# Start-up reordering (weight loads, small-vector loads, constant memsets), one final-threshold copy removed, and a relaxed wait on the mixed-output buffer

A Trainium2 kernel in raw Bass, reviewed for correctness before it was run.

## The reference

~~~python
import numpy as np
import jax
import jax.numpy as jnp
def _softmax(x, axis=-1):
    return jax.nn.softmax(x, axis=axis)
def _gelu(x):
    return jax.nn.gelu(x, approximate=True)
def _silu(x):
    return jax.nn.silu(x)
def _sigmoid(x):
    return jax.nn.sigmoid(x)
def _layernorm(x, axis=-1, eps=1e-05):
    m = jnp.mean(x, axis=axis, keepdims=True)
    v = jnp.var(x, axis=axis, keepdims=True)
    return (x - m) / jnp.sqrt(v + eps)
def _scatter_add(tgt, idx, src, axis=0):
    return tgt.at[idx].add(src)
def _segment_sum(src, seg, n):
    return jax.ops.segment_sum(src, seg, n)
kernel_name = 'mk_flamingo_gated_d1_seqx_r4_973ce6'
def setup_inputs(seed: int=0):
    np.random.seed(seed)
    _w = jnp.asarray
    def _rec_inputs():
        import jax
        import jax.numpy as jnp
        _rk = jax.random.key(seed)
        x = -0.0002928 + 1 * jax.random.normal(jax.random.fold_in(_rk, 1), (32, 256, 256), jnp.float32)
        _lenS = 256 - jax.random.randint(jax.random.fold_in(_rk, 7), (32,), 0, max(1, 256 // 4) + 1, jnp.int32)
        _lenS2 = 256 - jax.random.randint(jax.random.fold_in(_rk, 8), (32,), 0, max(1, 256 // 4) + 1, jnp.int32)
        _ctx_1024P = jax.random.normal(jax.random.fold_in(_rk, 11), (32, 16, 256), jnp.float32)
        _ctx_1024c = jax.random.dirichlet(jax.random.fold_in(_rk, 511), 0.3 * jnp.ones((16,), jnp.float32), (32, 256))
        _ctx_1024t = jnp.einsum('bsk,bkd->bsd', _ctx_1024c, _ctx_1024P)
        _ctx_1024t = _ctx_1024t * jax.lax.rsqrt(jnp.mean(jnp.square(_ctx_1024t)) + 1e-12) * 0.953939
        ctx_1024 = -1.39393e-06 + 0.999914 * (_ctx_1024t + 0.3 * jax.random.normal(jax.random.fold_in(_rk, 611), (32, 256, 256), jnp.float32))
        _g = jax.random.normal(jax.random.fold_in(_rk, 9001), (2, 1), jnp.float32)
        _g = jnp.sign(_g) * jnp.maximum(jnp.abs(_g), 1.0) + (_g == 0) * 1.0
        g_xattn = _g[0]
        g_ffn = _g[1]
        return (x, ctx_1024, g_xattn, g_ffn)
    x, ctx_1024, g_xattn, g_ffn = _rec_inputs()
    def _L0_xattn_setup():
        import jax, jax.numpy as jnp
        import numpy as np
        import math
        NUM_HEADS = 16
        TOPK = 64
        EMBED = 256
        def _topk_attention(Q, K, V, topk):
            d = Q.shape[-1]
            scores = jnp.einsum('bhqd,bhkd->bhqk', Q, K) / jnp.sqrt(jnp.asarray(d, Q.dtype))
            topk_scores, topk_idx = jax.lax.top_k(scores, topk)
            probs = jax.nn.softmax(topk_scores, axis=-1)
            gather = jax.vmap(jax.vmap(lambda Vbh, idx: Vbh[idx]))
            sel = gather(V, topk_idx)
            return jnp.einsum('bhqk,bhqkd->bhqd', probs, sel)
        key = jax.random.key(seed)
        ks = jax.random.split(key, 11)
        b, s, e = (2, 512, EMBED)
        scale = 1.0 / math.sqrt(e)
        inp = {'q': jax.random.normal(ks[0], (b, s, e), dtype=jnp.float32), 'k': jax.random.normal(ks[1], (b, s, e), dtype=jnp.float32), 'v': jax.random.normal(ks[2], (b, s, e), dtype=jnp.float32), 'Wq': jax.random.normal(ks[3], (e, e), dtype=jnp.float32) * scale, 'bq': jnp.zeros((e,), dtype=jnp.float32), 'Wk': jax.random.normal(ks[4], (e, e), dtype=jnp.float32) * scale, 'bk': jnp.zeros((e,), dtype=jnp.float32), 'Wv': jax.random.normal(ks[5], (e, e), dtype=jnp.float32) * scale, 'bv': jnp.zeros((e,), dtype=jnp.float32), 'Wo': jax.random.normal(ks[6], (e, e), dtype=jnp.float32) * scale, 'bo': jnp.zeros((e,), dtype=jnp.float32)}
        return inp
    _L0_xattn_all = _L0_xattn_setup()
    _L0_xattn_in = {k: v for k, v in _L0_xattn_all.items() if k in ('Wq', 'bq', 'Wk', 'bk', 'Wv', 'bv', 'Wo', 'bo')}
    del _L0_xattn_all
    def _L0_ffn_setup():
        import jax, jax.numpy as jnp
        import numpy as np
        FEATURES = 256
        D_IN = 256
        def fp8_gemm_optimized(x, input_scale, kernel, kernel_scale):
            s_in = input_scale[0]
            s_k = kernel_scale[0]
            x_q = (x.astype(jnp.float32) / s_in).astype(jnp.float8_e4m3fn)
            k_q = (kernel.astype(jnp.float32) / s_k).astype(jnp.float8_e4m3fn)
            y = jnp.dot(x_q.astype(jnp.float32), k_q.astype(jnp.float32), preferred_element_type=jnp.float32)
            return y * (s_in * s_k)
        key = jax.random.key(seed)
        kx, kk, kb = jax.random.split(key, 3)
        x = jax.random.normal(kx, (4, 2048, D_IN), dtype=jnp.float32)
        limit = np.sqrt(6.0 / (D_IN + FEATURES)).astype(np.float32)
        kernel = jax.random.uniform(kk, (D_IN, FEATURES), dtype=jnp.float32, minval=-limit, maxval=limit).astype(jnp.bfloat16)
        input_scale = jnp.ones((1,), dtype=jnp.float32)
        kernel_scale = jnp.ones((1,), dtype=jnp.float32)
        bias = jnp.zeros((FEATURES,), dtype=jnp.bfloat16)
        return {'x': x, 'kernel': kernel, 'input_scale': input_scale, 'kernel_scale': kernel_scale, 'bias': bias}
    _L0_ffn_all = _L0_ffn_setup()
    _L0_ffn_in = {k: v for k, v in _L0_ffn_all.items() if k in ('kernel', 'input_scale', 'kernel_scale', 'bias')}
    del _L0_ffn_all
    return {'x': x, 'ctx_1024': ctx_1024, 'g_xattn': g_xattn, 'g_ffn': g_ffn, 'L0_xattn_Wq': _L0_xattn_in['Wq'], 'L0_xattn_bq': _L0_xattn_in['bq'], 'L0_xattn_Wk': _L0_xattn_in['Wk'], 'L0_xattn_bk': _L0_xattn_in['bk'], 'L0_xattn_Wv': _L0_xattn_in['Wv'], 'L0_xattn_bv': _L0_xattn_in['bv'], 'L0_xattn_Wo': _L0_xattn_in['Wo'], 'L0_xattn_bo': _L0_xattn_in['bo'], 'L0_ffn_kernel': _L0_ffn_in['kernel'], 'L0_ffn_input_scale': _L0_ffn_in['input_scale'], 'L0_ffn_kernel_scale': _L0_ffn_in['kernel_scale'], 'L0_ffn_bias': _L0_ffn_in['bias']}
def reference(x, ctx_1024, g_xattn, g_ffn, L0_xattn_Wq, L0_xattn_bq, L0_xattn_Wk, L0_xattn_bk, L0_xattn_Wv, L0_xattn_bv, L0_xattn_Wo, L0_xattn_bo, L0_ffn_kernel, L0_ffn_input_scale, L0_ffn_kernel_scale, L0_ffn_bias):
    import jax
    import jax.numpy as jnp
    def _L0_xattn_ref(q, k, v, Wq, bq, Wk, bk, Wv, bv, Wo, bo):
        import jax, jax.numpy as jnp
        import numpy as np
        import math
        NUM_HEADS = 16
        TOPK = 64
        EMBED = 256
        def _topk_attention(Q, K, V, topk):
            d = Q.shape[-1]
            scores = jnp.einsum('bhqd,bhkd->bhqk', Q, K) / jnp.sqrt(jnp.asarray(d, Q.dtype))
            topk_scores, topk_idx = jax.lax.top_k(scores, topk)
            probs = jax.nn.softmax(topk_scores, axis=-1)
            gather = jax.vmap(jax.vmap(lambda Vbh, idx: Vbh[idx]))
            sel = gather(V, topk_idx)
            return jnp.einsum('bhqk,bhqkd->bhqd', probs, sel)
        b, s, e = q.shape
        h = NUM_HEADS
        d = e // h
        Q = (q @ Wq.T + bq).reshape(b, h, s, d)
        K = (k @ Wk.T + bk).reshape(b, h, s, d)
        V = (v @ Wv.T + bv).reshape(b, h, s, d)
        attn = _topk_attention(Q, K, V, TOPK)
        out = attn.reshape(b, s, e)
        return out @ Wo.T + bo
    def _L0_ffn_ref(x, kernel, input_scale, kernel_scale, bias):
        import jax, jax.numpy as jnp
        import numpy as np
        FEATURES = 256
        D_IN = 256
        def fp8_gemm_optimized(x, input_scale, kernel, kernel_scale):
            s_in = input_scale[0]
            s_k = kernel_scale[0]
            x_q = (x.astype(jnp.float32) / s_in).astype(jnp.float8_e4m3fn)
            k_q = (kernel.astype(jnp.float32) / s_k).astype(jnp.float8_e4m3fn)
            y = jnp.dot(x_q.astype(jnp.float32), k_q.astype(jnp.float32), preferred_element_type=jnp.float32)
            return y * (s_in * s_k)
        dtype = jnp.bfloat16
        x = x.astype(dtype)
        orig_shape = x.shape
        x2 = x.reshape(-1, x.shape[-1])
        y = fp8_gemm_optimized(x2, input_scale, kernel, kernel_scale)
        y = y.astype(dtype) + bias
        return y.reshape(orig_shape[:-1] + (FEATURES,))
    x = x + jnp.tanh(g_xattn[0]) * _L0_xattn_ref(_layernorm(x, axis=-1), ctx_1024, ctx_1024, L0_xattn_Wq, L0_xattn_bq, L0_xattn_Wk, L0_xattn_bk, L0_xattn_Wv, L0_xattn_bv, L0_xattn_Wo, L0_xattn_bo)
    x = x + jnp.tanh(g_ffn[0]) * _L0_ffn_ref(_layernorm(x, axis=-1), L0_ffn_kernel, L0_ffn_input_scale, L0_ffn_kernel_scale, L0_ffn_bias)
    return x
_drawn_inputs = setup_inputs
def setup_inputs(seed=0):
    import zlib
    import numpy as np
    out = dict(_drawn_inputs(seed))
    spreads = {'L0_xattn_bq': (0.0, 0.1),
     'L0_xattn_bk': (0.0, 0.1),
     'L0_xattn_bv': (0.0, 0.1),
     'L0_xattn_bo': (0.0, 0.1),
     'L0_ffn_bias': (0.0, 0.1)}
    factors = {}
    for name, (base, spread) in spreads.items():
        noise = np.random.default_rng([zlib.crc32(name.encode()), seed]).standard_normal(out[name].shape)
        drawn = base * np.exp(spread * noise) if base else spread * noise
        out[name] = jnp.asarray(drawn.astype(out[name].dtype))
    for name, factor in factors.items():
        out[name] = (out[name] * factor).astype(out[name].dtype)
    return out
~~~

## The kernel before

This version passed the check below.

Parts that the change does not touch are left out, as marked.

~~~python
from contextlib import ExitStack
import concourse.bass as bass
from concourse import mybir
ALU = mybir.AluOpType
ACT = mybir.ActivationFunctionType
AX = mybir.AxisListType
BF16 = mybir.dt.bfloat16
F32 = mybir.dt.float32
I32 = mybir.dt.int32
P = 128
NB = 32
TOK = 256
E = 256
D = 16
NJ = E // D
EC = E // P
TT = TOK // P
TOPK = 64
GH = 8
GT = 2 * GH
RING = 4
OPS = 3
MASKS = 4
PARTS = 3
SPLITS = 96
EPS = 1e-5
BIG = 3.0e38
DROP = 2.0 ** 100
Q_LEVELS = (0, 0, 1, 1, 0, 2)
K_LEVELS = (0, 1, 0, 1, 2, 0)
ROUNDS = TOPK // 8
GUIDES = 3
AIM = 60.5
WINDOW = 8
START = 0.6745
SLOPE = 0.0123 / 2
ROOT_BITS = 532487669.0
APART = 2.0 ** -6
WIDE = ((0, 1, 2, 3), (6, 7, 8, 9), (12, 13, 14, 15))
NARROW = ((4, 5), (10, 11), ())
HEADS = ((0, 1, 2), (3, 4, 5), (6, 7))
QUARTER = 4
FINAL_BEFORE = (0, 13, 26)
FINAL = 44
PICKED = 41
FCS = 4
MIX_LAG = 3
QUAD = 4
PAIR = 2
JUNK = 4
THIRDS = ((0, 1, 2, 3, 4), (5, 6, 7, 8, 9), (10, 11, 12, 13, 14, 15))
def at(count):
    return max(count, 0) if isinstance(count, int) else count
def head_of(g, n):
    return 4 * (n % 4) + 2 * g + n // 4
# ... lines 56 to 61 left out
def build(nc, x, ctx_in, g_x, g_f, Wq, bq, Wk, bk, Wv, bv, Wo, bo, fk, s_in, s_k, fb, out):
    with ExitStack() as stack:
        def sb(name, shape, dt=F32):
            return stack.enter_context(nc.sbuf_tensor(name, shape, dt))
        def ps(name, shape, dt=F32):
            return stack.enter_context(nc.psum_tensor(name, shape, dt))
        def sem(name):
            return stack.enter_context(nc.semaphore(name))
# ... lines 70 to 137 left out
        y_sb = sb("y_sb", [P, TT, E])
        magic_sb = sb("magic_sb", [P, TT, E])
        ysum_sb = rest[:]
        set_sb = recT[:]
        yabs_sb = masked[:, 2:2 + TT, :]
        xq_sb = sb("xq_sb", [P, TT, E], BF16)
        xqT = sb("xqT", [P, EC, TOK], BF16)
        f_sb = sb("f_sb", [P, TT, E], BF16)
        fbias_sb = masked[:, 2, :].bitcast(BF16).rearrange("p (t e) -> p t e", e=E)
        w_raw = score_sb[:, RING - 1, 0:EC, :]
        wT = [sb(f"wT{k}", [P, EC, E]) for k in range(4)]
        b_col = sb("b_col", [P, 3, EC])
        bo_row = sb("bo_row", [P, E])
        fb_row = sb("fb_row", [P, E], BF16)
        fk_sb = f_sb
        kq_sb = sb("kq_sb", [P, EC, E], BF16)
        gates = sb("gates", [P, 2])
        tg = sb("tg", [P, 2])
        scl = sb("scl", [P, 2])
        rscl = sb("rscl", [P, 2])
        oscl = sb("oscl", [P, 1])
        half_c = sb("half_c", [P, TT])
        ident = sb("ident", [P, P])
        identb = sb("identb", [P, P], BF16)
        dropb = sb("dropb", [P, P], BF16)
# ... lines 163 to 169 left out
        ps_s = ps("ps_s", [P, 2, 512])
        ps_e = ps("ps_e", [P, 2, 512])
        ps_o = ps("ps_o", [P, 512])
        ps_a = ps("ps_a", [P, 512])
        ps_b = ps("ps_b", [P, 512])
        ps_x = ps("ps_x", [P, 512])
        ps_mom = ps_b[0:D, 0:2 * NJ]
        ps_xb = ps_x[:, 0:TOK].bitcast(BF16)
        s_carrier = sem("register_waits_carried")
        s_w = sem("weights_loaded")
        s_small = sem("small_loaded")
        s_wps = sem("weight_in_psum")
        s_wev = sem("weight_evacuated")
        s_id = sem("constants_ready")
        s_tanh = sem("tanh_done")
        s_init = sem("setup_steps")
        s_kq = sem("kernel_quantised")
        s_x = sem("x_loaded")
        s_ctx = sem("ctx_loaded")
# ... lines 189 to 269 left out
        QK_MOVES = len(Q_LEVELS) * 16
        O_MOVES = (EC + 1) * 16
        V_MOVES = NJ * 16
        M_MOVES = 4 * PARTS * 16
        q_scr = nc.dram_tensor("q_scr", (3, E, TOK), BF16).ap()
        k_scr = nc.dram_tensor("k_scr", (3, E, TOK), BF16).ap()
        v_scr = nc.dram_tensor("v_scr", (TOK, E), F32).ap()
        o_scr = nc.dram_tensor("o_scr", (2 * D, NJ, TOK), F32).ap()
        r_scr = nc.dram_tensor("r_scr", (NJ, TOK), F32).ap()
        CONSTANTS = 35 + OPS
# ... lines 280 to 295 left out
        def _(sp):
# ... lines 297 to 337 left out
            def move_maxima(b, u):
                sp.wait_ge(s_pk, 5 * b + 5)
                carry(sp)
                sp.wait_ge(s_T, at(16 * (b - OPS + 1)))
                carry(sp)
                for k in range(PARTS):
# ... lines 344 to 346 left out
            def move_out(b):
                sp.wait_ge(s_O, 4 * b + 4)
                carry(sp)
                sp.wait_ge(s_Om, at(O_MOVES * b))
                carry(sp)
                for c in range(4):
                    sp.dma_start(o_scr[:, :, 64 * c:64 * c + 64], o_sb[32 * c:32 * c + 32]).then_inc(s_od, 16)
                sp.wait_ge(s_op, at(b))
                carry(sp)
                sp.wait_ge(s_rec, at(b))
                carry(sp)
                sp.wait_ge(s_od, 64 * (b + 1))
                carry(sp)
                for c in range(EC):
                    sp.dma_start(attT[:, c, :],
                                 o_scr[0:D, 8 * c:8 * c + 8].rearrange("d j t -> j d t")).then_inc(s_Om, 16)
                sp.dma_start(den_sb[:], one_run(o_scr[D])).then_inc(s_Om, 16)
            def spread_reciprocals(b):
                sp.wait_ge(s_rec, b + 1)
# ... lines 366 to 373 left out
                for c in range(EC):
                    rows = r_scr[8 * c:8 * c + 8].rearrange("j (o t) -> j o t", o=1).to_broadcast([8, D, TOK])
                    sp.dma_start(recT[:, c, :], rows).then_inc(s_rb, 16)
            def store(b, p):
                sp.wait_ge(s_res, b + 1)
                carry(sp)
                sp.dma_start(one(out_dram, b), x_res[p][:]).then_inc(s_out, 16)
                sp.wait_ge(s_out, 16 * (b + 1))
                carry(sp)
            for k, w in enumerate((Wq, Wk, Wv, Wo)):
                sp.wait_ge(s_wps, at(k))
                sp.dma_start(w_raw, w.rearrange("(c p) i -> p c i", p=P)).then_inc(s_w, 16)
                if k == 0:
                    load_front(0)
            load_front(1)
            move_operands(0)
            move_values(0, 0)
            move_operands(1)
            load_front(2)
            def batch(b, p, u, has):
                if has(-2):
                    spread_reciprocals(b - 2)
                if has(3):
                    load_front(b + 3)
# ... lines 398 to 416 left out
        @block.gpsimd
        def _(pool):
            nc.gpsimd.memset(ident[:], 0.0).then_inc(s_id, 1)
            pool.wait_ge(s_id, 1)
            nc.gpsimd.affine_select(out=ident[:], in_=ident[:], compare_op=ALU.not_equal, fill=1.0, base=0,
                                    pattern=[[-1, P]], channel_multiplier=1).then_inc(s_id, 1)
            pool.wait_ge(s_id, 2)
            nc.gpsimd.tensor_copy(identb[:], ident[:]).then_inc(s_id, 1)
            nc.gpsimd.tensor_scalar(dropb[:], ident[:], -DROP, None, ALU.mult).then_inc(s_id, 1)
            for u in range(OPS):
                pool.wait_ge(s_id, 4 + u)
                nc.gpsimd.memset(ks[u][SPLITS:SPLITS + PARTS], -1.0).then_inc(s_id, 1)
            pool.wait_ge(s_id, 4 + OPS)
            for p in range(2):
                nc.gpsimd.memset(v_aug[p][:, :, D:2 * D], 1.0).then_inc(s_id, 1)
            nc.gpsimd.memset(half_c[:], -0.5).then_inc(s_id, 1)
            nc.gpsimd.memset(ones_c[:], 1.0).then_inc(s_id, 1)
            nc.gpsimd.memset(ones_r[:], 1.0).then_inc(s_id, 1)
            nc.gpsimd.memset(limits[:, 0:2, :], 0.0).then_inc(s_id, 1)
            nc.gpsimd.memset(limits[:, 2, :], (WINDOW - 1) ** 2 + 0.5).then_inc(s_id, 1)
            for t in range(GT):
                nc.gpsimd.memset(numbers[:, t:t + 1], float(t + 1)).then_inc(s_id, 1)
            for r in range(WINDOW):
                nc.gpsimd.memset(ranks[:, r:r + 1], float(TOPK - r)).then_inc(s_id, 1)
            with nc.allow_non_contiguous_dma(reason="small vectors"):
                for k, v in enumerate((bq, bk, bv)):
                    pool.dma_start(b_col[:, k, :], v.rearrange("(c p) -> p c", p=P)).then_inc(s_small, 16)
                pool.dma_start(bv_row[:], bv.rearrange("(o n) -> o n", o=1)).then_inc(s_small, 16)
                for dst, v in ((bo_row, bo), (fb_row, fb)):
                    pool.dma_start(dst[:], v.rearrange("(o n) -> o n", o=1).to_broadcast([P, E])).then_inc(s_small, 16)
                for k, v in enumerate((g_x, g_f)):
                    pool.dma_start(gates[:, k:k + 1], v.rearrange("(o n) -> o n", o=1).to_broadcast([P, 1])).then_inc(s_small, 16)
                for k, v in enumerate((s_in, s_k)):
                    pool.dma_start(scl[:, k:k + 1], v.rearrange("(o n) -> o n", o=1).to_broadcast([P, 1])).then_inc(s_small, 16)
                pool.dma_start(fk_sb[:], fk.rearrange("(c p) n -> p c n", p=P)).then_inc(s_small, 16)
            pool.wait_ge(s_id, CONSTANTS)
            def layernorm(b, k, src, dst):
                pool.wait_ge(s_mv[k], b + 1)
                carry(pool)
                nc.gpsimd.tensor_scalar(var[k][:], mv[k][:, :, 1], EPS, None, ALU.add).then_inc(s_ln[k], 1)
                pool.wait_ge(s_ln[k], 4 * b + 1)
                nc.gpsimd.tensor_tensor(rstd[k][:], var[k][:], half_c[:], ALU.pow).then_inc(s_ln[k], 1)
                pool.wait_ge(s_ln[k], 4 * b + 2)
                nc.gpsimd.tensor_tensor(nmr[k][:], mv[k][:, :, 0], rstd[k][:], ALU.mult).then_inc(s_ln[k], 1)
                pool.wait_ge(s_ln[k], 4 * b + 3)
# ... lines 462 to 498 left out
            def operands_by_head(b, u, k):
                pool.wait_ge((s_qm, s_km)[k], QK_MOVES * (b + 1))
                carry(pool)
                pool.wait_ge(s_T, at(16 * (b - OPS + 1)))
                carry(pool)
                for j in range(0, NJ, NJ // 4):
# ... lines 505 to 527 left out
            def normalise_attention(b, p):
# ... lines 529 to 532 left out
                pool.wait_ge(s_rb, 16 * EC * (b + 1))
                pool.wait_ge(s_Om, O_MOVES * (b + 1))
                nc.gpsimd.tensor_tensor(attT[:], attT[:], recT[:], ALU.mult).then_inc(s_norm, 1)
            def second_layernorm(b, p):
# ... lines 537 to 539 left out
            def round_tokens(b, squared):
                pool.wait_ge(s_mg, b + 1)
                pool.wait_ge(s_ks, squared)
                carry(pool)
                nc.gpsimd.tensor_tensor(ysum_sb, y_sb[:], magic_sb[:], ALU.add).then_inc(s_add, 1)
                pool.wait_ge(s_add, b + 1)
                pool.wait_ge(s_qt, at(b))
                nc.gpsimd.tensor_tensor(xq_sb[:], ysum_sb, magic_sb[:], ALU.subtract).then_inc(s_q, 1)
                pool.wait_ge(s_nan, 2 * b + 2)
                carry(pool)
                nc.gpsimd.tensor_scalar(nanrow[:], rowmax[:], 464.0, 3.0e38, ALU.is_gt, ALU.mult).then_inc(s_nn, 1)
                pool.wait_ge(s_nn, 3 * b + 1)
                carry(pool)
                nc.gpsimd.tensor_scalar(nanrow[:], nanrow[:], 3.0e38, None, ALU.mult).then_inc(s_nn, 1)
                pool.wait_ge(s_nn, 3 * b + 2)
                carry(pool)
                nc.gpsimd.tensor_tensor(rowmax[:], nanrow[:], nanrow[:], ALU.subtract).then_inc(s_nn, 1)
            front_layernorm(0)
            split_operands(0)
            front_layernorm(1)
            for k in range(2):
                operands_by_head(0, 0, k)
            split_operands(1)
            for k in range(2):
                operands_by_head(1, 1, k)
            front_layernorm(2)
            def batch(b, p, u, has):
                gather_maxima(b, p)
# ... lines 568 to 577 left out
                if has(2):
                    operands_by_head(b + 2, (u + 2) % OPS, 1)
                if has(3):
                    front_layernorm(b + 3)
            pool.wait_ge(s_init, 3)
            schedule(pool, batch)
            round_tokens(NB - 3, NB)
            for b in (NB - 2, NB - 1):
                normalise_attention(b, b % 2)
                second_layernorm(b, b % 2)
                round_tokens(b, NB)
        @block.tensor
        def _(pe):
            pe.wait_ge(s_id, CONSTANTS)
            for k in range(4):
                pe.wait_ge(s_w, 16 * (k + 1))
                pe.wait_ge(s_wev, at(k))
                for ic in range(EC):
                    for oc in range(EC):
                        ins = nc.tensor.transpose(ps_a[:, ic * E + oc * P:ic * E + oc * P + P],
                                                  w_raw[:, oc, ic * P:ic * P + P], ident[:])
                ins.then_inc(s_wps, 1)
            pe.wait_ge(s_wev, 4)
            def front_transposes(b, taken, estimated):
                pe.wait_ge(s_xn[0], b + 1)
                pe.wait_ge(s_mo, taken)
                pe.wait_ge(s_ge, estimated)
                pe.wait_ge(s_ctx, 16 * b + 16)
                pe.wait_ge(s_pv, at(b))
                pe.wait_ge(s_pe, at(2 * b))
                for dst, src in ((ps_a, xn_sb), (ps_b, ctx_sb)):
                    for c in range(EC):
                        for t in range(TT):
                            ins = nc.tensor.transpose(dst[:, c * TOK + t * P:c * TOK + t * P + P],
                                                      src[:, t, c * P:c * P + P], ident[:])
                ins.then_inc(s_ft, 1)
# ... lines 614 to 652 left out
            def scores(b, u, g, n):
                H = 16 * b + GH * g + n
# ... lines 655 to 664 left out
            def exponents(b, p, u, g, n):
                H = 16 * b + GH * g + n
# ... lines 667 to 679 left out
            def mix(b, p, u, g, pair):
                H = 16 * b + GH * g + PAIR * pair
# ... lines 682 to 721 left out
            def sum_unsure(i, updated, fed):
                pe.wait_ge(s_x1, at(updated))
                pe.wait_ge(s_f, at(fed))
                pe.wait_ge(s_flag, i + 1)
                nc.tensor.matmul(ps_x[0:1, 0:GT], ones_c[:], unsure_b[:], start=True, stop=True).then_inc(s_fsum, 1)
            for b in range(2):
                front_transposes(b, 0, 0)
                project(b, 0, 0)
                project(b, 1, 0)
                if b == 0:
                    project_values(0)
            pe.wait_ge(s_pd, 2)
            pe.wait_ge(s_pe, 4)
            key_moments(0)
            for g in range(2):
                for n in range(GH):
                    scores(0, 0, g, n)
                pe.wait_ge(s_mo, 1)
                gauss(0, 0, g, 4, 4)
            key_moments(1)
            def batch(b, p, u, has):
                for g in range(2):
                    mb, mp, mu, mg = (b - 1, 1 - p, (u - 1) % OPS, 1) if g == 0 else (b, p, u, 0)
                    mixes = g == 1 or has(-1)
                    def lagged(n):
# ... lines 747 to 790 left out
            LAST = (NB - 1) % OPS
# ... lines 792 to 808 left out
            for b in (NB - 2, NB - 1):
                if b == NB - 1:
                    out_project(b, 2 * NB)
                ffn_transposes(b, 2 * NB)
                ffn_matmul(b)
        @block.scalar
        def _(act):
            for k in range(4):
                act.wait_ge(s_wps, k + 1)
                nc.scalar.copy(wT[k][:].rearrange("p c e -> p (c e)"), ps_a[:]).then_inc(s_wev, 1)
            act.wait_ge(s_small, 16 * 11)
            nc.scalar.activation(tg[:], gates[:], ACT.Tanh).then_inc(s_tanh, 1)
            def evacuate_front(b):
                act.wait_ge(s_ft, b + 1)
                act.wait_ge(s_fp, at(2 * b))
                act.wait_ge(s_fv, at(b))
                nc.scalar.copy(xT[:].rearrange("p c t -> p (c t)"), ps_a[:]).then_inc(s_fe, 1)
                nc.scalar.copy(cT[:].rearrange("p c t -> p (c t)"), ps_b[:]).then_inc(s_fe, 1)
            def evacuate_projection(b, k):
                act.wait_ge(s_fp, 2 * b + k + 1)
# ... lines 829 to 836 left out
            def evacuate_values(b):
                act.wait_ge(s_fv, b + 1)
                act.wait_ge(s_vd, at(16 * b))
                nc.scalar.copy(proj[2][:].rearrange("p t e -> p (t e)"), ps_a[:]).then_inc(s_pv, 1)
            def guide_counts(i, slot, r, tiles):
                for t in tiles:
# ... lines 843 to 849 left out
            def evacuate_moments(b):
                act.wait_ge(s_mom, b + 1)
                act.wait_ge(s_W, at(b))
                nc.scalar.copy(key_stats[:], ps_mom).then_inc(s_mo, 1)
            def evacuate_gauss(i):
                act.wait_ge(s_gs, i + 1)
                act.wait_ge(s_st, at(3 * i))
                act.wait_ge(s_fin, at(FINAL * (i - 2)))
                both = ps_b[:, 0:(D + 1) * GT].rearrange("p (t d) -> p t d", d=D + 1)
                nc.scalar.activation(gauss_sq, both[:, :, 0:D], ACT.Square)
                nc.scalar.copy(gauss_mean[:], both[:, :, D]).then_inc(s_ge, 1)
            def final_counts(i, slot, r, counted):
                act.wait_ge(s_last, i + 1)
# ... lines 863 to 867 left out
            def masks_of(i, slot, n):
                H = GH * i + n
                act.wait_ge(s_sel, i + 1)
                act.wait_ge(s_T, at(H - MASKS + 1))
                for jh in range(2):
                    t = 2 * n + jh
                    ins = nc.scalar.activation(unfit[:, n % MASKS, jh, :], score_sb[:, slot, t, :], ACT.Relu, scale=-1.0,
                                               bias=thr[:, slot, t:t + 1])
                ins.then_inc(s_P, 1)
            def exps(i, n):
                H = GH * i + n
                act.wait_ge(s_T, H + 1)
                act.wait_ge(s_PV, at(H - QUAD + 1))
                nc.scalar.activation(pT_sb[:, n % QUAD, :], ps_e[:, n % 2, :], ACT.Exp).then_inc(s_PT, 1)
            def evacuate_mixed(b, g, half):
                if g == 0 and half == 0:
                    act.wait_ge(s_Om, at(O_MOVES * b))
                act.wait_ge(s_PV, 16 * b + 8 * g + 4 * half + 4)
                q = 2 * g + half
                nc.scalar.copy(o_sb[:, :, D * q:D * q + D],
                               ps_o[:, half * TOK:(half + 1) * TOK].rearrange("p (j t) -> p j t", t=D)).then_inc(s_O, 1)
            def evacuate_quantised(b):
                act.wait_ge(s_qt, b + 1)
                act.wait_ge(s_fm, at(b))
                nc.scalar.copy(xqT[:].rearrange("p c t -> p (c t)"), ps_xb).then_inc(s_qe, 1)
            def evacuate_ffn(b):
                act.wait_ge(s_fm, b + 1)
                act.wait_ge(s_fb, at(b))
                nc.scalar.activation(f_sb[:].rearrange("p t e -> p (t e)"), ps_x[:], ACT.Copy, scale=oscl[:]).then_inc(s_f, 1)
            act.wait_ge(s_init, 3)
            act.wait_ge(s_id, CONSTANTS)
            for b in range(2):
                evacuate_front(b)
                evacuate_projection(b, 0)
                evacuate_projection(b, 1)
                if b == 0:
                    evacuate_values(0)
            def batch(b, p, u, has):
                for g in range(2):
                    mb, mp, mu, mg = (b - 1, 1 - p, (u - 1) % OPS, 1) if g == 0 else (b, p, u, 0)
                    mixes = g == 1 or has(-1)
                    guided = g == 0 or has(1)
# ... lines 910 to 933 left out
                            evacuate_front(b + 2)
                        if has(2) and (g, r) == (0, 2):
                            evacuate_projection(b + 2, 0)
                        if has(2) and (g, r) == (1, 0):
                            evacuate_projection(b + 2, 1)
                        if has(-3) and (g, r) == (0, 1):
                            evacuate_quantised(b - 3)
                        if has(-3) and (g, r) == (0, 2):
                            evacuate_ffn(b - 3)
            evacuate_moments(0)
            for g in range(2):
                evacuate_gauss(g)
            for r in range(GUIDES):
                guide_counts(0, 0, r, range(GT))
            schedule(act, batch)
            for n in range(GH + MIX_LAG):
                if n < GH:
                    masks_of(2 * NB - 1, RING - 1, n)
                exps(2 * NB - 1 if n >= MIX_LAG else 2 * NB - 2, (n - MIX_LAG) % GH)
                if n == 0:
# ... lines 954 to 967 left out
        def _(dve):
# ... lines 969 to 972 left out
                dve.wait_ge(s_bn[k], at(TT * b + TT))
                carry(dve)
                for t in range(TT):
                    ins = nc.vector.bn_aggr(mv[k][:, t, :], stat6[k][:, t, :])
                ins.then_inc(s_mv[k], 1)
            def front_moments(b):
                dve.wait_ge(s_x, 16 * (b + 1))
                moments(b, 0, x_in)
            front_moments(0)
            dve.wait_ge(s_id, CONSTANTS)
            nc.vector.tensor_reduce(pick_dims[:], ident[:].rearrange("p (k d) -> p d k", d=D), AX.X, ALU.add).then_inc(s_pd, 1)
            dve.wait_ge(s_pd, 1)
            nc.vector.tensor_scalar(pick_dims[:], pick_dims[:], 1.0 / TOK, None, ALU.mult).then_inc(s_pd, 1)
            dve.wait_ge(s_small, 16 * 11)
            nc.vector.tensor_scalar(b_col[:, 0, :], b_col[:, 0, :], D ** -0.5, None, ALU.mult).then_inc(s_init, 1)
            nc.vector.tensor_tensor(oscl[:], scl[:, 0:1], scl[:, 1:2], ALU.mult).then_inc(s_init, 1)
            dve.wait_ge(s_tanh, 1)
            nc.vector.tensor_scalar(bo_row[:], bo_row[:], tg[:, 0:1], None, ALU.mult).then_inc(s_init, 1)
            nc.vector.reciprocal(rscl[:], scl[:]).then_inc(s_init, 1)
            dve.wait_ge(s_init, 4)
            def exponent(dst, src):
                return nc.vector.tensor_scalar(dst.bitcast(I32), src.bitcast(I32), 0x7F800000, None, ALU.bitwise_and)
            def magnitude(dst, src):
                return nc.vector.tensor_scalar(dst.bitcast(I32), src.bitcast(I32), 0x7FFFFFFF, None, ALU.bitwise_and)
            def magic(dst):
                return nc.vector.tensor_scalar(dst, dst, 2.0 ** -6, 1.5 * 2.0 ** 20, ALU.max, ALU.mult)
            def link(ins, value):
# ... lines 1000 to 1009 left out
            link(nc.vector.tensor_tensor(magic_sb[:], set_sb, set_sb, ALU.subtract), 13)
            nc.vector.tensor_tensor(kq_sb[:], y_sb[:], magic_sb[:], ALU.add).then_inc(s_kq, 1)
            dve.wait_ge(s_kq, 1)
            def copy_scores(i, slot, n, jh):
                H = GH * i + n
                if jh == 0:
                    dve.wait_ge(s_S, H + 1)
                    dve.wait_ge(s_P, at(H - RING * GH + 1))
                t = 2 * n + jh
                ins = nc.vector.tensor_scalar(score_sb[:, slot, t, :], ps_s[:, n % 2, jh * TOK:(jh + 1) * TOK], 0.0, None, ALU.add, ALU.max, accum_out=mx[:, slot, t:t + 1])
                if jh == 1:
                    ins.then_inc(s_copied, 1)
            def sum_keys(b):
# ... lines 1023 to 1025 left out
                nc.vector.tensor_reduce(key_sums[:, 1], rest[:].rearrange("p c (h t) -> p c h t", t=D), AX.X,
                                        ALU.add).then_inc(s_ks, 1)
            def root(dst, src):
                return nc.vector.tensor_scalar(dst.bitcast(I32), src.bitcast(I32), 0.5, ROOT_BITS, ALU.mult, ALU.add)
            def weigh_keys(b):
# ... lines 1031 to 1040 left out
                carry(dve)
                nc.vector.tensor_scalar(key_var[:], key_var[:], 0.0, None, ALU.max).then_inc(s_wd, 1)
                dve.wait_ge(s_wd, 4 * b + 3)
                carry(dve)
# ... lines 1045 to 1050 left out
            def start_thresholds(i, slot):
# ... lines 1052 to 1059 left out
                carry(dve)
                nc.vector.tensor_reduce(variance[:], gauss_sq, AX.X, ALU.add).then_inc(s_st, 1)
                dve.wait_ge(s_st, 3 * i + 1)
                carry(dve)
                root(sd[:], variance[:]).then_inc(s_st, 1)
                dve.wait_ge(s_st, 3 * i + 2)
                carry(dve)
                nc.vector.scalar_tensor_tensor(guess[slot % 2][:, 0, 0, :], sd[:], START, gauss_mean[:], ALU.mult, ALU.add).then_inc(s_st, 1)
                dve.wait_ge(s_st, 3 * i + 3)
                carry(dve)
                dve.sem_inc(s_thr, 1)
            def update_thresholds(i, slot, r):
# ... lines 1072 to 1075 left out
                nc.vector.tensor_scalar(off, count[slot % 2][:], -1.0, TOK - 2 * AIM + r * APART, ALU.mult,
                                        ALU.add).then_inc(s_upd, 1)
                yield
                dve.wait_ge(s_upd, 1)
# ... lines 1080 to 1090 left out
                if r == 0:
                    nc.vector.tensor_tensor(points[:, 1, 0, :], x, step[:], ALU.add).then_inc(s_thr, 1)
                    dve.sem_clear(s_upd)
                    return
                if r == 1:
                    nc.vector.tensor_scalar(across[:], product[:, 2, :], 0.0, None, ALU.is_lt)
                if r == 2:
                    nc.vector.tensor_tensor(flags[:], product[:], limits[:], ALU.is_lt).then_inc(s_upd, 1)
                    yield
                    dve.wait_ge(s_upd, 3)
                    nc.vector.copy_predicated(points[:, 0], flags[:, 1:2, :].to_broadcast([P, 2, GT]), points[:, 1])
                    nc.vector.tensor_tensor(across[:], flags[:, 0, :], flags[:, 1, :], ALU.max).then_inc(s_upd, 1)
                    yield
                    dve.wait_ge(s_upd, 4)
# ... lines 1105 to 1118 left out
                if r == 1:
                    nc.vector.tensor_tensor(points[:, 2, 0, :], x, step[:], ALU.add).then_inc(s_thr, 1)
                    dve.sem_clear(s_upd)
                    return
                dve.wait_ge(s_fc, at(FCS * i))
                carry(dve)
                dve.wait_ge(s_fin, at(FINAL * (i - 1) + PICKED))
                carry(dve)
                nc.vector.tensor_tensor(following[:, :, 0], x, step[:], ALU.add).then_inc(s_upd, 1)
                yield
                dve.wait_ge(s_upd, done + 4)
                nc.vector.copy_predicated(following[:, :, 0], flags[:, 2, :], x).then_inc(s_last, 1)
                dve.sem_clear(s_upd)
            def final_tiles(i, slot, r):
# ... lines 1133 to 1139 left out
                for k, t in enumerate(wide):
                    nc.vector.tensor_scalar(masked[:, k, :], score_sb[:, slot, t, :], following[:, t, 0:1], None,
                                            ALU.is_gt, ALU.add, accum_out=final_count[:, t:t + 1]).then_inc(s_fin, 1)
                yield
                dve.wait_ge(s_fin, base + QUARTER)
                scores = score_sb[:, slot, wide[0]:wide[0] + QUARTER, :]
                nc.vector.scalar_tensor_tensor(masked[:], masked[:], -BIG, scores,
                                               ALU.mult, ALU.add).then_inc(s_fin, 1)
                yield
                dve.wait_ge(s_fin, base + QUARTER + 1)
                carry(dve)
                for k, t in enumerate(wide):
                    nc.vector.max(following[:, t, 1:], masked[:, k, :]).then_inc(s_fin, 1)
                yield
                base += 2 * QUARTER + 1
                if narrow:
                    dve.wait_ge(s_fin, base)
                    carry(dve)
                    for k, t in enumerate(narrow):
                        nc.vector.scalar_tensor_tensor(masked[:, k, :], score_sb[:, slot, t, :], following[:, t, 0:1],
                                                       score_sb[:, slot, t, :], ALU.is_le, ALU.mult).then_inc(s_fin, 1)
                yield
                if narrow:
                    dve.wait_ge(s_fin, base + len(narrow))
                    carry(dve)
                    for k, t in enumerate(narrow):
                        nc.vector.max(following[:, t, 1:], masked[:, k, :]).then_inc(s_fin, 1)
            def final_thresholds(i, slot):
                base = FINAL * i + 35
# ... lines 1169 to 1172 left out
                carry(dve)
                nc.vector.tensor_scalar(by_scalar, by_scalar, -0.5, TOK / 2, ALU.mult, ALU.add).then_inc(s_fin, 1)
                nc.vector.tensor_tensor(s65[:], following[:, :, 1], following[:, :, 0], ALU.is_ge).then_inc(s_fin, 1)
                yield
                dve.wait_ge(s_fin, base + 2)
                carry(dve)
                nc.vector.scalar_tensor_tensor(s64[:], s65[:], 4.0 * TOK, final_count[:],
                                               ALU.mult, ALU.add).then_inc(s_fin, 1)
                counts = s64[:].rearrange("p (t o) -> p t o", o=1).to_broadcast([P, GT, WINDOW])
                places = ranks[:].rearrange("p (o r) -> p o r", o=1).to_broadcast([P, GT, WINDOW])
# ... lines 1183 to 1185 left out
                nc.vector.tensor_tensor(place[:], counts, places, ALU.is_equal).then_inc(s_fin, 1)
                yield
                dve.wait_ge(s_fin, base + 4)
                carry(dve)
                nc.vector.tensor_tensor(pick[:], place[:], following[:, :, 0:WINDOW], ALU.mult).then_inc(s_fin, 1)
                nc.vector.tensor_tensor(pick65[:], place[:], following[:, :, 1:1 + WINDOW], ALU.mult).then_inc(s_fin, 1)
                yield
                dve.wait_ge(s_fin, base + 6)
                carry(dve)
                nc.vector.tensor_reduce(s64[:], pick[:], AX.X, ALU.add).then_inc(s_fin, 1)
                nc.vector.tensor_reduce(s65[:], pick65[:], AX.X, ALU.add).then_inc(s_fin, 1)
                yield
                dve.wait_ge(s_fin, base + 8)
                carry(dve)
                nc.vector.tensor_copy(thr[:, slot, :], s64[:]).then_inc(s_fin, 1)
                nc.vector.scalar_tensor_tensor(unsure_b[:], s65[:], 0.0, s64[:], ALU.max, ALU.is_ge).then_inc(s_flag, 1)
            def select_tile(slot, t):
                s = score_sb[:, slot, bass.ds(t, 1), :].rearrange("p o k -> p (o k)")
                rest_of = work[:, 0, :]
                by_token = "p (j t) -> p t j"
                nc.vector.tensor_scalar(thr[:, slot, bass.ds(t, 1)], thr[:, slot, bass.ds(t, 1)], 0.0, -0.5,
                                        ALU.mult, ALU.add)
                nc.vector.tensor_copy(rest_of.rearrange("p (t j) -> p t j", t=D), s.rearrange(by_token, t=D)).then_inc(s_step, 1)
                for r in range(ROUNDS):
                    dve.wait_ge(s_step, 2 * r + 1)
                    nc.vector.max(max8[:], rest_of).then_inc(s_step, 1)
                    dve.wait_ge(s_step, 2 * r + 2)
                    nc.vector.match_replace(rest_of, max8[:], rest_of, -BIG).then_inc(s_step, 1)
# ... lines 1214 to 1255 left out
            def invert(b):
                dve.wait_ge(s_Om, O_MOVES * (b + 1))
                dve.wait_ge(s_rd, at(16 * b))
                nc.vector.reciprocal(rec_sb[:], den_sb[:]).then_inc(s_rec, 1)
# ... lines 1260 to 1268 left out
            def prepare_rounding(b, masked_free):
# ... lines 1270 to 1278 left out
                dve.wait_ge(s_nan, 2 * b + 1)
                nc.vector.tensor_reduce(rowmax[:], yabs_sb, AX.X, ALU.max).then_inc(s_nan, 1)
                dve.wait_ge(s_nan, 2 * b + 2)
            def finish(b, p, masked_free):
# ... lines 1283 to 1285 left out
                for t in range(TT):
                    ins = nc.vector.scalar_tensor_tensor(fbias_sb[:, t, :], f_sb[:, t, :], rowmax[:, t:t + 1], fb_row[:],
                                                         ALU.add, ALU.add)
                ins.then_inc(s_fb, 1)
                dve.wait_ge(s_fb, b + 1)
                nc.vector.scalar_tensor_tensor(x_res[p][:], fbias_sb, tg[:, 1:2], x_res[p][:],
                                               ALU.mult, ALU.add).then_inc(s_res, 1)
                dve.wait_ge(s_res, b + 1)
                carry(dve)
            front_moments(1)
            sum_keys(0)
            weigh_keys(0)
            for i in range(2):
                for n in range(GH):
                    copy_scores(i, i, n, 0)
                    copy_scores(i, i, n, 1)
                if i == 0:
                    start_thresholds(0, 0)
            for r in range(GUIDES):
# ... lines 1305 to 1311 left out
            def batch(b, p, u, has):
                for g in range(2):
# ... lines 1314 to 1319 left out
                    guided = g == 0 or has(1)
                    def copy(n, jh):
                        if has(1):
                            copy_scores(i + 2, fresh, n, jh)
# ... lines 1324 to 1372 left out
            settle(2 * NB - 1, RING - 1)
            dve.wait_ge(s_fin, FINAL * 2 * NB)
            prepare_rounding(NB - 3, FINAL * 2 * NB)
            invert(NB - 2)
# ... lines 1377 to 1384 left out
INS = ['x', 'ctx_1024', 'g_xattn', 'g_ffn', 'L0_xattn_Wq', 'L0_xattn_bq', 'L0_xattn_Wk', 'L0_xattn_bk', 'L0_xattn_Wv',
       'L0_xattn_bv', 'L0_xattn_Wo', 'L0_xattn_bo', 'L0_ffn_kernel', 'L0_ffn_input_scale', 'L0_ffn_kernel_scale',
       'L0_ffn_bias']
def kernel(**inputs):
# ... lines 1389 to 1394 left out
    for name in INS:
        a = _np.ascontiguousarray(inputs[name])
        arrays[f"in_{name}"] = a
        args.append(nc.dram_tensor(f"in_{name}", a.shape, _mybir.dt.from_np(a.dtype), kind="ExternalInput").ap())
    args.append(nc.dram_tensor("out_0", (NB, TOK, E), F32, kind="ExternalOutput").ap())
# ... lines 1400 to 1403 left out
~~~

## The change

The change shortens the kernel's prologue. The four weight matrices load at once into separate parts of a score slot and are transposed through two PSUM banks. The small vectors move to the SP queue, and constants not needed early are filled after the first layernorm. In the steady loop, the threshold reduce writes `thr` directly, which saves one copy and one `s_fin` step per half batch. ScalarE now reuses `o_sb` as soon as its stores have read it, rather than after the gather back from DRAM.

~~~diff
--- before.py
+++ after.py
@@ -40,9 +40,9 @@
 NARROW = ((4, 5), (10, 11), ())
 HEADS = ((0, 1, 2), (3, 4, 5), (6, 7))
 QUARTER = 4
 FINAL_BEFORE = (0, 13, 26)
-FINAL = 44
+FINAL = 43
 PICKED = 41
 FCS = 4
 MIX_LAG = 3
 QUAD = 4
@@ -143,9 +143,9 @@
         xq_sb = sb("xq_sb", [P, TT, E], BF16)
         xqT = sb("xqT", [P, EC, TOK], BF16)
         f_sb = sb("f_sb", [P, TT, E], BF16)
         fbias_sb = masked[:, 2, :].bitcast(BF16).rearrange("p (t e) -> p t e", e=E)
-        w_raw = score_sb[:, RING - 1, 0:EC, :]
+        w_raw = [score_sb[:, RING - 1, EC * k:EC * k + EC, :] for k in range(4)]
         wT = [sb(f"wT{k}", [P, EC, E]) for k in range(4)]
         b_col = sb("b_col", [P, 3, EC])
         bo_row = sb("bo_row", [P, E])
         fb_row = sb("fb_row", [P, E], BF16)
@@ -175,9 +175,9 @@
         ps_x = ps("ps_x", [P, 512])
         ps_mom = ps_b[0:D, 0:2 * NJ]
         ps_xb = ps_x[:, 0:TOK].bitcast(BF16)
         s_carrier = sem("register_waits_carried")
-        s_w = sem("weights_loaded")
+        s_w = [sem(f"weight_loaded{k}") for k in range(4)]
         s_small = sem("small_loaded")
         s_wps = sem("weight_in_psum")
         s_wev = sem("weight_evacuated")
         s_id = sem("constants_ready")
@@ -380,12 +380,22 @@
                 sp.dma_start(one(out_dram, b), x_res[p][:]).then_inc(s_out, 16)
                 sp.wait_ge(s_out, 16 * (b + 1))
                 carry(sp)
             for k, w in enumerate((Wq, Wk, Wv, Wo)):
-                sp.wait_ge(s_wps, at(k))
-                sp.dma_start(w_raw, w.rearrange("(c p) i -> p c i", p=P)).then_inc(s_w, 16)
+                sp.dma_start(w_raw[k], w.rearrange("(c p) i -> p c i", p=P)).then_inc(s_w[k], 16)
                 if k == 0:
                     load_front(0)
+            with nc.allow_non_contiguous_dma(reason="small vectors"):
+                for k, v in enumerate((bq, bk, bv)):
+                    sp.dma_start(b_col[:, k, :], v.rearrange("(c p) -> p c", p=P)).then_inc(s_small, 16)
+                sp.dma_start(bv_row[:], bv.rearrange("(o n) -> o n", o=1)).then_inc(s_small, 16)
+                for dst, v in ((bo_row, bo), (fb_row, fb)):
+                    sp.dma_start(dst[:], v.rearrange("(o n) -> o n", o=1).to_broadcast([P, E])).then_inc(s_small, 16)
+                for k, v in enumerate((g_x, g_f)):
+                    sp.dma_start(gates[:, k:k + 1], v.rearrange("(o n) -> o n", o=1).to_broadcast([P, 1])).then_inc(s_small, 16)
+                for k, v in enumerate((s_in, s_k)):
+                    sp.dma_start(scl[:, k:k + 1], v.rearrange("(o n) -> o n", o=1).to_broadcast([P, 1])).then_inc(s_small, 16)
+                sp.dma_start(fk_sb[:], fk.rearrange("(c p) n -> p c n", p=P)).then_inc(s_small, 16)
             load_front(1)
             move_operands(0)
             move_values(0, 0)
             move_operands(1)
@@ -422,35 +432,11 @@
                                     pattern=[[-1, P]], channel_multiplier=1).then_inc(s_id, 1)
             pool.wait_ge(s_id, 2)
             nc.gpsimd.tensor_copy(identb[:], ident[:]).then_inc(s_id, 1)
             nc.gpsimd.tensor_scalar(dropb[:], ident[:], -DROP, None, ALU.mult).then_inc(s_id, 1)
-            for u in range(OPS):
-                pool.wait_ge(s_id, 4 + u)
-                nc.gpsimd.memset(ks[u][SPLITS:SPLITS + PARTS], -1.0).then_inc(s_id, 1)
-            pool.wait_ge(s_id, 4 + OPS)
-            for p in range(2):
-                nc.gpsimd.memset(v_aug[p][:, :, D:2 * D], 1.0).then_inc(s_id, 1)
             nc.gpsimd.memset(half_c[:], -0.5).then_inc(s_id, 1)
-            nc.gpsimd.memset(ones_c[:], 1.0).then_inc(s_id, 1)
             nc.gpsimd.memset(ones_r[:], 1.0).then_inc(s_id, 1)
-            nc.gpsimd.memset(limits[:, 0:2, :], 0.0).then_inc(s_id, 1)
-            nc.gpsimd.memset(limits[:, 2, :], (WINDOW - 1) ** 2 + 0.5).then_inc(s_id, 1)
-            for t in range(GT):
-                nc.gpsimd.memset(numbers[:, t:t + 1], float(t + 1)).then_inc(s_id, 1)
-            for r in range(WINDOW):
-                nc.gpsimd.memset(ranks[:, r:r + 1], float(TOPK - r)).then_inc(s_id, 1)
-            with nc.allow_non_contiguous_dma(reason="small vectors"):
-                for k, v in enumerate((bq, bk, bv)):
-                    pool.dma_start(b_col[:, k, :], v.rearrange("(c p) -> p c", p=P)).then_inc(s_small, 16)
-                pool.dma_start(bv_row[:], bv.rearrange("(o n) -> o n", o=1)).then_inc(s_small, 16)
-                for dst, v in ((bo_row, bo), (fb_row, fb)):
-                    pool.dma_start(dst[:], v.rearrange("(o n) -> o n", o=1).to_broadcast([P, E])).then_inc(s_small, 16)
-                for k, v in enumerate((g_x, g_f)):
-                    pool.dma_start(gates[:, k:k + 1], v.rearrange("(o n) -> o n", o=1).to_broadcast([P, 1])).then_inc(s_small, 16)
-                for k, v in enumerate((s_in, s_k)):
-                    pool.dma_start(scl[:, k:k + 1], v.rearrange("(o n) -> o n", o=1).to_broadcast([P, 1])).then_inc(s_small, 16)
-                pool.dma_start(fk_sb[:], fk.rearrange("(c p) n -> p c n", p=P)).then_inc(s_small, 16)
-            pool.wait_ge(s_id, CONSTANTS)
+            pool.wait_ge(s_id, 6)
             def layernorm(b, k, src, dst):
                 pool.wait_ge(s_mv[k], b + 1)
                 carry(pool)
                 nc.gpsimd.tensor_scalar(var[k][:], mv[k][:, :, 1], EPS, None, ALU.add).then_inc(s_ln[k], 1)
@@ -554,8 +540,19 @@
                 pool.wait_ge(s_nn, 3 * b + 2)
                 carry(pool)
                 nc.gpsimd.tensor_tensor(rowmax[:], nanrow[:], nanrow[:], ALU.subtract).then_inc(s_nn, 1)
             front_layernorm(0)
+            for u in range(OPS):
+                nc.gpsimd.memset(ks[u][SPLITS:SPLITS + PARTS], -1.0).then_inc(s_id, 1)
+            for p in range(2):
+                nc.gpsimd.memset(v_aug[p][:, :, D:2 * D], 1.0).then_inc(s_id, 1)
+            nc.gpsimd.memset(ones_c[:], 1.0).then_inc(s_id, 1)
+            nc.gpsimd.memset(limits[:, 0:2, :], 0.0).then_inc(s_id, 1)
+            nc.gpsimd.memset(limits[:, 2, :], (WINDOW - 1) ** 2 + 0.5).then_inc(s_id, 1)
+            for t in range(GT):
+                nc.gpsimd.memset(numbers[:, t:t + 1], float(t + 1)).then_inc(s_id, 1)
+            for r in range(WINDOW):
+                nc.gpsimd.memset(ranks[:, r:r + 1], float(TOPK - r)).then_inc(s_id, 1)
             split_operands(0)
             front_layernorm(1)
             for k in range(2):
                 operands_by_head(0, 0, k)
@@ -587,16 +584,16 @@
                 second_layernorm(b, b % 2)
                 round_tokens(b, NB)
         @block.tensor
         def _(pe):
-            pe.wait_ge(s_id, CONSTANTS)
+            pe.wait_ge(s_id, 6)
             for k in range(4):
-                pe.wait_ge(s_w, 16 * (k + 1))
-                pe.wait_ge(s_wev, at(k))
+                pe.wait_ge(s_w[k], 16)
+                pe.wait_ge(s_wev, at(k - 1))
                 for ic in range(EC):
                     for oc in range(EC):
-                        ins = nc.tensor.transpose(ps_a[:, ic * E + oc * P:ic * E + oc * P + P],
-                                                  w_raw[:, oc, ic * P:ic * P + P], ident[:])
+                        ins = nc.tensor.transpose((ps_a, ps_b)[k % 2][:, ic * E + oc * P:ic * E + oc * P + P],
+                                                  w_raw[k][:, oc, ic * P:ic * P + P], ident[:])
                 ins.then_inc(s_wps, 1)
             pe.wait_ge(s_wev, 4)
             def front_transposes(b, taken, estimated):
                 pe.wait_ge(s_xn[0], b + 1)
@@ -729,8 +726,9 @@
                 project(b, 0, 0)
                 project(b, 1, 0)
                 if b == 0:
                     project_values(0)
+            pe.wait_ge(s_id, CONSTANTS)
             pe.wait_ge(s_pd, 2)
             pe.wait_ge(s_pe, 4)
             key_moments(0)
             for g in range(2):
@@ -814,9 +812,9 @@
         @block.scalar
         def _(act):
             for k in range(4):
                 act.wait_ge(s_wps, k + 1)
-                nc.scalar.copy(wT[k][:].rearrange("p c e -> p (c e)"), ps_a[:]).then_inc(s_wev, 1)
+                nc.scalar.copy(wT[k][:].rearrange("p c e -> p (c e)"), (ps_a, ps_b)[k % 2][:]).then_inc(s_wev, 1)
             act.wait_ge(s_small, 16 * 11)
             nc.scalar.activation(tg[:], gates[:], ACT.Tanh).then_inc(s_tanh, 1)
             def evacuate_front(b):
                 act.wait_ge(s_ft, b + 1)
@@ -880,9 +878,9 @@
                 act.wait_ge(s_PV, at(H - QUAD + 1))
                 nc.scalar.activation(pT_sb[:, n % QUAD, :], ps_e[:, n % 2, :], ACT.Exp).then_inc(s_PT, 1)
             def evacuate_mixed(b, g, half):
                 if g == 0 and half == 0:
-                    act.wait_ge(s_Om, at(O_MOVES * b))
+                    act.wait_ge(s_od, at(64 * b))
                 act.wait_ge(s_PV, 16 * b + 8 * g + 4 * half + 4)
                 q = 2 * g + half
                 nc.scalar.copy(o_sb[:, :, D * q:D * q + D],
                                ps_o[:, half * TOK:(half + 1) * TOK].rearrange("p (j t) -> p j t", t=D)).then_inc(s_O, 1)
@@ -894,9 +892,8 @@
                 act.wait_ge(s_fm, b + 1)
                 act.wait_ge(s_fb, at(b))
                 nc.scalar.activation(f_sb[:].rearrange("p t e -> p (t e)"), ps_x[:], ACT.Copy, scale=oscl[:]).then_inc(s_f, 1)
             act.wait_ge(s_init, 3)
-            act.wait_ge(s_id, CONSTANTS)
             for b in range(2):
                 evacuate_front(b)
                 evacuate_projection(b, 0)
                 evacuate_projection(b, 1)
@@ -939,8 +936,9 @@
                         if has(-3) and (g, r) == (0, 1):
                             evacuate_quantised(b - 3)
                         if has(-3) and (g, r) == (0, 2):
                             evacuate_ffn(b - 3)
+            act.wait_ge(s_id, CONSTANTS)
             evacuate_moments(0)
             for g in range(2):
                 evacuate_gauss(g)
             for r in range(GUIDES):
@@ -978,9 +976,9 @@
             def front_moments(b):
                 dve.wait_ge(s_x, 16 * (b + 1))
                 moments(b, 0, x_in)
             front_moments(0)
-            dve.wait_ge(s_id, CONSTANTS)
+            dve.wait_ge(s_id, 6)
             nc.vector.tensor_reduce(pick_dims[:], ident[:].rearrange("p (k d) -> p d k", d=D), AX.X, ALU.add).then_inc(s_pd, 1)
             dve.wait_ge(s_pd, 1)
             nc.vector.tensor_scalar(pick_dims[:], pick_dims[:], 1.0 / TOK, None, ALU.mult).then_inc(s_pd, 1)
             dve.wait_ge(s_small, 16 * 11)
@@ -1191,15 +1189,14 @@
                 nc.vector.tensor_tensor(pick65[:], place[:], following[:, :, 1:1 + WINDOW], ALU.mult).then_inc(s_fin, 1)
                 yield
                 dve.wait_ge(s_fin, base + 6)
                 carry(dve)
-                nc.vector.tensor_reduce(s64[:], pick[:], AX.X, ALU.add).then_inc(s_fin, 1)
+                nc.vector.tensor_reduce(thr[:, slot, :], pick[:], AX.X, ALU.add).then_inc(s_fin, 1)
                 nc.vector.tensor_reduce(s65[:], pick65[:], AX.X, ALU.add).then_inc(s_fin, 1)
                 yield
                 dve.wait_ge(s_fin, base + 8)
                 carry(dve)
-                nc.vector.tensor_copy(thr[:, slot, :], s64[:]).then_inc(s_fin, 1)
-                nc.vector.scalar_tensor_tensor(unsure_b[:], s65[:], 0.0, s64[:], ALU.max, ALU.is_ge).then_inc(s_flag, 1)
+                nc.vector.scalar_tensor_tensor(unsure_b[:], s65[:], 0.0, thr[:, slot, :], ALU.max, ALU.is_ge).then_inc(s_flag, 1)
             def select_tile(slot, t):
                 s = score_sb[:, slot, bass.ds(t, 1), :].rearrange("p o k -> p (o k)")
                 rest_of = work[:, 0, :]
                 by_token = "p (j t) -> p t j"
@@ -1291,8 +1288,9 @@
                 nc.vector.scalar_tensor_tensor(x_res[p][:], fbias_sb, tg[:, 1:2], x_res[p][:],
                                                ALU.mult, ALU.add).then_inc(s_res, 1)
                 dve.wait_ge(s_res, b + 1)
                 carry(dve)
+            dve.wait_ge(s_id, CONSTANTS)
             front_moments(1)
             sum_keys(0)
             weigh_keys(0)
             for i in range(2):
~~~

## The check

The check is the build for the chip, then a run in the instruction-level simulator with its race detector on. The run must end, and the outputs must be finite and agree with the reference within bounds. The ways it can end:

A. it passes
B. a data race: two accesses to the same memory (SBUF, PSUM or DRAM) that nothing orders, a PSUM bank conflict among them
C. a semaphore race: a wait that different increments can meet, or an increment or clear that is not ordered with a wait and can change what the wait sees
D. deadlock or hang: instructions wait on each other for ever, whether the build finds the cycle, the simulator stops, or the run times out
E. NaN or inf turns up in an output or on the way
F. wrong values: finite, but they differ from the reference by more than the check allows
G. a read of memory that was never written or still holds another tile's data, or an access out of bounds
H. the build refuses the kernel: no space, an operand or instruction that the hardware rules do not allow, or a check of the builder such as low-precision accumulation
I. the chip stops the program with an error

## The review, before the run

**`s_fin` counts.** `final_tiles` gives 4+1+4 increments for the wide tiles and 2+2 for the narrow ones. That is 13, 13 and 9, or 35, which matches `FINAL_BEFORE` and `base = FINAL * i + 35`. `final_thresholds` then adds 2, 1, 1, 2 and 2, so 35+8 = 43 = `FINAL`. `PICKED` = 41 is still the point after both pick multiplies. The last wait, `base + 8`, equals `FINAL * (i + 1)`.

**`thr` written by the reduce.** The shape is right: `pick` [P, GT, 8] reduces over X to [P, GT]. The `unsure_b` instruction waits for `base + 8`, so both reduces are complete before it reads them. ScalarE's earlier reads of the same slot (half batch i-4) are closed by `dve.wait_ge(s_P, at(H - RING * GH + 1))` in `copy_scores`, long before this write. `s64` now keeps the counts, and no shown line reads it as a threshold. `evacuate_gauss` waits for `FINAL * (i - 2)`. That value is now reached at the `pick65` reduce, when the pick buffers have already been read.

**Weights.** `w_raw[k]` covers tiles 2k and 2k+1 of slot 3, so 8 of 16 tiles, all disjoint. Each load has its own semaphore, so four loads in flight cannot satisfy one another's waits. PSUM alternates `ps_a` and `ps_b`. For k=2 the wait is `s_wev` ≥ 1 (copy 0 of `ps_a` done), and for k=3 it is ≥ 2 (copy 1 of `ps_b` done). `pe.wait_ge(s_wev, 4)` protects both banks before `front_transposes`. Slot 3 is first overwritten by `copy_scores` for i=3, behind `s_S` from later TensorE work.

**Small vectors.** 3+1+2+2+2+1 = 11 transfers, and both waiters ask for `16 * 11`, the full total. Source and destination dtypes match (`fk` and `fb` are bf16), so the hardware descriptor queue is legal for these plain loads; the Trainium skill's "DMA: Bandwidth & Descriptors" page reserves casts and accumulates for GpSimd. SP no longer waits on `s_wps`, so it has one dependency fewer and no new cycle. `load_front(1)` must order itself, since the old `s_wps` waits said nothing about x or ctx.

**Constants.** The first group is ident, select, identb, dropb, `half_c` and `ones_r`: 6. The later group is 3+2+1+2+16+8 = 32, so the total is 38 = `35 + OPS`. Pool itself waits for 6 before adding more, so the value 6 is unambiguous. Early users are served: ident for the transposes and `pick_dims`, `half_c` for the layernorm, and presumably `ones_r` for the value bias. TensorE waits for `CONSTANTS` before `key_moments(0)`, ScalarE before `evacuate_moments(0)`, and VectorE before `front_moments(1)`. Pool reaches the memsets after `front_layernorm(0)`, which needs only `front_moments(0)`. VectorE issues that before any `s_id` wait, so there is no cycle.

**Memsets against moved data.** This deserves the least trust, because TensorE no longer starts after all constants. The `v_aug` memset fills `D:2 * D`, beside the moved values, and the `ks` memset fills partitions 96–98, beside the operands. The bytes are disjoint. `split_operands(0)` also follows the memsets in Pool order. SP's `move_operands(0)` should depend on that split and precedes `move_values(0, 0)`, so the transfers come later in any case. The dropped `4 + u` waits guarded no shared bytes. Setup aliases (`rest`, `recT`, `masked`) do not touch these tiles in the shown lines.

**`o_sb` reuse.** SP reads `o_sb` with four transfers, 64 on `s_od` per batch. `act.wait_ge(s_od, at(64 * b))` therefore means every read through batch b-1 is done. Batch b's stores need `s_O` ≥ 4b+4, which ScalarE produces later, so the wait is unambiguous. `o_scr` keeps its own guard, `sp.wait_ge(s_Om, at(O_MOVES * b))` in `move_out`. VectorE's `invert` and Pool's `normalise_attention` still wait on `s_Om` themselves.

**Resources and numerics.** Three more semaphores and no new SBUF or PSUM. Values are unchanged.

Chances: A 88%, B 5%, C 1%, D 2%, E 0.5%, F 1.5%, G 1%, H 0.8%, I 0.2%.
Forecast: A

## The result

The version failed with a data race.

~~~text
RaceCondition: Serialization hazard (Pool instruction with Q7 core 6 writing SBUF partitions 96-111 then Pool instruction with Q7 core 0 writing SBUF partitions 96-111): the earlier instruction is Pool instruction #17 and engine Pool is only synchronized with Pool instructions through #15 when the current instruction issues; two Q7 cores both reading, or both writing, the same 16 SBUF partitions at the same time can corrupt data and hang the Pool engine (seen on trn2 hardware). Make the Pool engine wait for the earlier instruction's completion before it issues the current one.
Earlier instruction:
I-1891 :  PL TensorScalarPtr out=[dt.float32@x_in_set+256:[[512, 128], [1, 256]]] in=[dt.float32@x_in_set+256:[[512, 128], [1, 256]], dt.float32@rstd_0_set+1:[[2, 128], [1, 1]], dt.float32@nmr_0_set+1:[[2, 128], [1, 1]]] op0=AluOpType.mult reverse0=False op1=AluOpType.add reverse1=False apply_transpose=False is_tensor_scalar_addr=False is_scalar_tensor_tensor=False is_tensor_tensor_scan=False negate_second_output=False  update:S[normalised0]++1
Current instruction:
I-1892 :  PL Memset out=[dt.bfloat16@ks0_set+393216:[[4096, 3], [1, 4096]]] mode=Const constant=49024  update:S[constants_ready]++1
~~~

## The repair

A later version passed the same check. Against the failing version:

~~~diff
--- before.py
+++ after.py
@@ -535,20 +535,23 @@
                 carry(pool)
                 nc.gpsimd.tensor_scalar(nanrow[:], rowmax[:], 464.0, 3.0e38, ALU.is_gt, ALU.mult).then_inc(s_nn, 1)
                 pool.wait_ge(s_nn, 3 * b + 1)
                 carry(pool)
                 nc.gpsimd.tensor_scalar(nanrow[:], nanrow[:], 3.0e38, None, ALU.mult).then_inc(s_nn, 1)
                 pool.wait_ge(s_nn, 3 * b + 2)
                 carry(pool)
                 nc.gpsimd.tensor_tensor(rowmax[:], nanrow[:], nanrow[:], ALU.subtract).then_inc(s_nn, 1)
             front_layernorm(0)
+            pool.wait_ge(s_xn[0], 1)
             for u in range(OPS):
+                pool.wait_ge(s_id, 6 + u)
                 nc.gpsimd.memset(ks[u][SPLITS:SPLITS + PARTS], -1.0).then_inc(s_id, 1)
+            pool.wait_ge(s_id, 6 + OPS)
             for p in range(2):
                 nc.gpsimd.memset(v_aug[p][:, :, D:2 * D], 1.0).then_inc(s_id, 1)
             nc.gpsimd.memset(ones_c[:], 1.0).then_inc(s_id, 1)
             nc.gpsimd.memset(limits[:, 0:2, :], 0.0).then_inc(s_id, 1)
             nc.gpsimd.memset(limits[:, 2, :], (WINDOW - 1) ** 2 + 0.5).then_inc(s_id, 1)
             for t in range(GT):
                 nc.gpsimd.memset(numbers[:, t:t + 1], float(t + 1)).then_inc(s_id, 1)
             for r in range(WINDOW):
                 nc.gpsimd.memset(ranks[:, r:r + 1], float(TOPK - r)).then_inc(s_id, 1)
~~~

## Why

**The fault.** The change moved the `ks` memsets behind `front_layernorm(0)` and dropped the Pool waits around them. The failing version reads:

- `front_layernorm(0)`
- `nc.gpsimd.memset(ks[u][SPLITS:SPLITS + PARTS], -1.0).then_inc(s_id, 1)` for each `u`
- `nc.gpsimd.memset(v_aug[p][:, :, D:2 * D], 1.0).then_inc(s_id, 1)` for each `p`

No wait stands between these groups.

`SPLITS` is 96 and `PARTS` is 3, so each `ks` memset covers partitions 96–98. The message says Q7 core 0 does this write, in the block 96–111. The preceding layernorm instruction covers 128 partitions, so core 6 writes that same block for it. That core 0 serves the first partitions of an instruction that starts at 96 is inferred from the message. The Trainium skill's "GPSIMD Engine Reference" lists 96–111 within core 0's reach.

That page also says a core begins the next Pool instruction once its own share of the last is done, and that completion does not hold back the next instruction. Core 0 can finish partitions 0–15 of the layernorm and start the memset while core 6 is still writing 96–111. The bytes differ (`x_in_set` and `ks0_set`). The hazard is two cores writing one 16-partition block.

The earlier instruction writes `x_in_set+256`, the second 256-element tile of each row, and raises `normalised0`. The waits shown in `layernorm` are on `s_mv` and `s_ln`, for the statistics steps. None is on the final multiply and add. This agrees with Pool being synchronised through #15 while the earlier instruction is #17.

**Why the version before passed.** Four constants preceded the `ks` memsets. `pool.wait_ge(s_id, 4 + u)` at `u` = 0 meant all four were complete. `pool.wait_ge(s_id, 4 + OPS)` then held `v_aug` until the last `ks` memset was done.

**The repair.**

- `pool.wait_ge(s_xn[0], 1)` removes the reported pair. The layernorm's last instruction raises that semaphore, and the memset issues only after it completes.
- `pool.wait_ge(s_id, 6 + OPS)` waits for 9, which is six early constants plus three `ks` memsets. It closes the mirror pair, core 0 finishing a `ks` memset while another core starts on 96–111 for `v_aug`. The allocation of `v_aug` is not printed. That this pair would have been reported next was not run.
- `pool.wait_ge(s_id, 6 + u)` is already met at `u` = 0 by the earlier `pool.wait_ge(s_id, 6)`. At 1 and 2 it separates memsets that start at the same partition and so, by the same reasoning, run on the same core. No run tells whether these waits are needed.

These are real completion waits, so they cure the overlap and do not merely quiet the check.

The weight semaphores, the two-bank transposes, the SP small-vector loads, `FINAL = 43`, the direct `thr` reduce and the `s_od` wait are untouched by the repair, and the repaired version passed. They have nothing to do with the failure.

**Not settled.** The smallest sufficient set of waits is not shown. Neither is how the tool numbers Pool instructions, since part of `layernorm` is left out.

## On a chip

Yes, it can do harm: the tool's message says two Q7 cores writing the same 16 partitions at once "can corrupt data and hang the Pool engine (seen on trn2 hardware)". The GPSIMD page supports the overlap, since it says consecutive Pool instructions do not hold the cores back from one another. No chip run of this kernel is shown.

## The review in hindsight

The review picked the right place under "Memsets against moved data", even calling it the least trusted, and read the partitions correctly as 96–98. It then closed it with "The bytes are disjoint" and "The dropped `4 + u` waits guarded no shared bytes." This assumed that a Pool wait on Pool's own semaphore can only protect bytes. It weighed `front_layernorm(0)`, which now precedes the first `ks` memset, for a cycle and not for an overlap.

The old code gave the clue. Pool waited on its own `s_id` before each memset starting at partition 96 and once after the group, while the long run of memsets that followed had no waits between them. The waits for 1 and 2 protect `ident`; those around the `ks` memsets protect no shared bytes, which points to the start partition. The GPSIMD page says Pool order does not bind the eight cores together. Asking what `pool.wait_ge(s_id, 4 + OPS)` was for, and what now preceded the first `ks` memset, leads to the unwaited layernorm write.

The other findings, such as 38 constants, 43 steps and the `s_od` wait, stand: the repaired version keeps them and passes.

## What to carry to other kernels

When Pool instructions are moved or their waits removed, look at each instruction's start partition as well as its bytes. One that starts away from partition 0 may run on a different Q7 core than a full-height neighbour uses for the same 16 partitions. Two cores both writing that block, or by the tool's message both reading it, need a completion wait between them even if the tiles are disjoint. Check that such an instruction waits for the completion of the Pool instructions now before it, and that those after it wait for its own. Before deleting an engine's wait on its own semaphore, find out which pair of instructions it separated.
